# A change to a kernel

A Trainium2 kernel in raw Bass. Each change is traced through the code before it is run; then its result is given, and at the end why.

## The inputs

The reference program's inputs, by name, type and shape:

~~~text
x: float32 [8, 128, 128]
cond_512: float32 [8, 64]
L0_cond_W_dec: float32 [64, 3870]
L0_cond_b_dec: float32 [3870]
L0_cond_V: float32 [30, 128]
L0_ffn_q_w: float32 [128, 128]
L0_ffn_q_b: float32 [128]
L0_ffn_k_w: float32 [128, 64]
L0_ffn_k_b: float32 [64]
L0_ffn_v_w: float32 [128, 64]
L0_ffn_v_b: float32 [64]
L0_ffn_o_w: float32 [128, 128]
L0_ffn_o_b: float32 [128]
L0_ffn_router_w: float32 [128, 8]
L0_ffn_router_b: float32 [8]
L0_ffn_w1: float32 [8, 128, 256]
L0_ffn_b1: float32 [8, 256]
L0_ffn_w2: float32 [8, 256, 128]
L0_ffn_b2: float32 [8, 128]
L1_cond_k_aff_w: float32 [128, 64]
L1_cond_k_aff_b: float32 [128]
L1_cond_k_w: float32 [128, 128]
L1_cond_k_b: float32 [128]
L1_cond_o_aff_w: float32 [128, 64]
L1_cond_o_aff_b: float32 [128]
L1_cond_o_w: float32 [128, 128]
L1_cond_o_b: float32 [128]
L1_ffn_router_w: float32 [8, 128]
L1_ffn_w1: float32 [8, 128, 512]
L1_ffn_w2: float32 [8, 512, 128]
~~~

## The kernel

This version passes the check below. Parts that the changes do not touch are left out, as marked.

~~~python
from contextlib import ExitStack
import concourse.bass as bass
from concourse import mybir
BATCH, SEQ, D = 8, 128, 128
TOK = BATCH * SEQ
HALF = 512
HALVES = TOK // HALF
PER_HALF = HALF // SEQ
COND = 64
RANK = 30
HEADS, KPH = 16, 4
GROUPS = HEADS // 4
E = 8
CHUNKS = (256 // 128, 512 // 128)
H1, D1 = 16, D // 16
NEAR = H1 // 2 + 1
MOE_SCALE = 0.3
DEMOD_EPS = 1e-8
TOP_EPS = 1e-8
F32 = mybir.dt.float32
FR = mybir.dt.float32r
F16 = mybir.dt.float16
ALU = mybir.AluOpType
ACT = mybir.ActivationFunctionType
AX = mybir.AxisListType
def columns(*fields):
    at, found = 0, {}
    for name, width in fields:
        found[name] = (at, at + width)
        at += width
    return found, at
COND_AT, COND_W = columns(("wdec", RANK * D), ("ubias", 128), ("cond", BATCH), ("kaff", D), ("oaff", D))
QKV = 3 * HEADS * KPH
PROJ_AT, PROJ_W = columns(("vt", 128), ("w", QKV), ("bias", QKV), ("one", 1), ("mq", 1), ("mk", 1), ("vrep", 128))
CONST_AT, CONST_W = columns(
    ("ident", 128), ("wk", D), ("wk_t", D), ("wo_t", D), ("kb", D), ("ow", GROUPS * D), ("rw0", E), ("rw1", E),
    ("rb", BATCH * E), ("rank", BATCH * E), ("b1", E * CHUNKS[0]), ("ob0", 1), ("ob1", 1))
JOBS = [(layer, e, half) for layer in range(2) for e in range(E) for half in range(HALVES)]
CHUNK_LIST = [(j, fc) for j, (layer, _, _) in enumerate(JOBS) for fc in range(CHUNKS[layer])]
FIRST_CHUNK = {j: c for c, (j, fc) in enumerate(CHUNK_LIST) if fc == 0}
END_CHUNK = {j: c + 1 for c, (j, fc) in enumerate(CHUNK_LIST)}
JOBS_PER_LAYER = E * HALVES
WARM_UP = 14
LAG = 2
def program(nc, cond_pack, proj_pack, x_t, const_pack, sel_pack, w_layer0, w_layer1, out):
    with ExitStack() as ctx:
        def sb(name, shape, dt=F32):
            return ctx.enter_context(nc.sbuf_tensor(name, shape, dt))
        def sem(name):
            return ctx.enter_context(nc.semaphore(name))
        bank = [ctx.enter_context(nc.psum_tensor(f"bank{i}", [128, 512], F32)) for i in range(8)]
        early = sb("early", [128, COND_W])
        condp = early[0:COND + 1, :]
        ao = early[:, 0:GROUPS * TOK].rearrange("p (g n) -> p g n", g=GROUPS)
        projp = sb("projp", [128, PROJ_W])
        g = sb("g", [128, 3, 512])
        cbs = sb("cbs", [128, 2, 512])
        xT = sb("xT", [128, TOK])
        const = sb("const", [128, CONST_W])
        selp = sb("selp", [16, E * 128 + 128])
        raw = sb("raw", [128, 2, 1024])
        def C(name):
            a, b = CONST_AT[name]
            return const[:, a:b]
        def PP(name):
            a, b = PROJ_AT[name]
            return projp[:, a:b]
        def CP(name):
            a, b = COND_AT[name]
            return condp[:, a:b]
        ones32 = sb("ones32", [128, 32])
        eps = sb("eps", [128, 1])
        ident16 = sb("ident16", [128, 128], F16)
        sel = sb("sel", [16, E * 128], FR)
        urep = sb("urep", [128, BATCH, 4, 32])
        ubias = sb("ubias", [128, 8])
        wfull = sb("wfull", [128, QKV])
        wc = sb("wc", [128, QKV], FR)
        wst = sb("wst", [128, 2, 512], FR)
        vst = sb("vst", [128, 128], FR)
        ts = sb("ts", [128, TOK], FR)
        hi16 = sb("hi16", [128, 2, 512], F16)
        kop = sb("kop", [128, GROUPS, TOK], F16)
        val = sb("val", [128, BATCH, 512])
        qop = sb("qop", [128, 2, 512], F16)
        negm = sb("negm", [128, 2, GROUPS, 128], F16)
        probs = sb("probs", [128, 2, 4, 512])
        rz = sb("rz", [128, 512])
        newton = sb("newton", [128, 512])
        xhs = sb("xhs", [128, TOK])
        mo = sb("mo", [128, TOK])
        mo_hi = sb("mo_hi", [128, TOK], FR)
        mo_lo = sb("mo_lo", [128, TOK], FR)
        w_hi = sb("w_hi", [128, 3 * 1024], FR)
        w_lo = sb("w_lo", [128, 3 * 1024], FR)
        g_hi = sb("g_hi", [128, 3, 512], FR)
        g_lo = sb("g_lo", [128, 3, 512], FR)
        weighted = sb("weighted", [128, 2, 512])
        acc = xT
        x1 = sb("x1", [128, TOK])
        rt = sb("rt", [128, 8, BATCH, E])
        rs = sb("rs", [128, 8, BATCH, 1])
        parts = sb("parts", [128, BATCH, 2 * E], FR)
        comb_t = sb("comb_t", [16, HALVES, HALF], FR)
        style = sb("style", [128, 2, BATCH])
        style2 = sb("style2", [128, 2, BATCH])
        wsq = sb("wsq", [128, 2, D])
        demod = sb("demod", [128, 2, BATCH])
        wmod = sb("wmod", [128, BATCH, D])
        kx2 = val[:, 0:4, :].rearrange("p a b -> p (a b)").rearrange("p (b c) -> p b c", b=BATCH)
        gram = val[:, 4:6, :].rearrange("p t (s h) -> p t s h", s=H1)
        amat = val[:, 6:8, :].rearrange("p i (t s h) -> p i t s h", t=2, s=H1)
        dots = early[:, 0:2 * NEAR * D]
        att_t = early[:, 2 * NEAR * D:2 * NEAR * D + 2 * SEQ].rearrange("p (i c) -> p i c", i=2)
        diag = probs[:, 0, 0:2, :].rearrange("p a b -> p (a b)").rearrange("p (b c) -> p b c", b=BATCH)
        prod = probs[:, :, :, :].rearrange("p i a b -> p i (a b)")
        small = sb("small", [128, 2, 2, 2, H1])
        def view(t, first, dims):
            a = t[:, ...] if not isinstance(t, bass.AP) else t
            return bass.AP(tensor=a.tensor, offset=a.offset + first, ap=[list(a.ap[0]), *[list(x) for x in dims]])
        ld_proj, ld_cond, ld_x, ld_const = sem("ld_proj"), sem("ld_cond"), sem("ld_x"), sem("ld_const")
        ld_w = [sem("ld_w_even"), sem("ld_w_odd")]
        stored = sem("stored")
        zeros_made, consts_made = sem("zeros_made"), sem("consts_made")
        wstack_mm, wstack_done = sem("wstack_mm"), sem("wstack_done")
        u_mm, u_done = sem("u_mm"), sem("u_done")
        demod_mm, demod_read, diag_done = sem("demod_mm"), sem("demod_read"), sem("diag_done")
        wmod_mm, wmod_done, wsq_done, val_clear = sem("wmod_mm"), sem("wmod_done"), sem("wsq_done"), sem("val_clear")
        t_mm, t_hi, t_done = sem("t_mm"), sem("t_hi"), sem("t_done")
        proj_mm, k_hi, k_done, v_done, hs_done = sem("proj_mm"), sem("k_hi"), sem("k_done"), sem("v_done"), sem("hs_done")
        q_mm, q_hi, s1_mm, mx_done = sem("q_mm"), sem("q_hi"), sem("s1_mm"), sem("mx_done")
        negm_mm, q_done, s2_mm, exp_done = sem("negm_mm"), sem("q_done"), sem("s2_mm"), sem("exp_done")
        av_mm, log_done, inv_done, ao_done = sem("av_mm"), sem("log_done"), sem("inv_done"), sem("ao_done")
        mo_mm, mo_done, mo_split = sem("mo_mm"), sem("mo_done"), sem("mo_split")
        rt_mm, rt_sub, rt_exp, parts_done = sem("rt_mm"), sem("rt_sub"), sem("rt_exp"), sem("parts_done")
        parts_tr, comb_done, b2_mm, acc_init = sem("parts_tr"), sem("comb_done"), sem("b2_mm"), sem("acc_init")
        w_done, h_mm, gelu_done, hi_done, lo_done, y_mm = (
            sem("w_done"), sem("h_mm"), sem("gelu_done"), sem("hi_done"), sem("lo_done"), sem("y_mm"))
        cb_mm, cb_read, weighted_done, acc_done, x1_done = (
            sem("cb_mm"), sem("cb_read"), sem("weighted_done"), sem("acc_done"), sem("x1_done"))
        kx_dup = sem("kx_dup")
        kx_mm, kx_done, sub_done, soft_exp, a_done, prod_near, prod_far = (
            sem("kx_mm"), sem("kx_done"), sem("sub_done"), sem("soft_exp"), sem("a_done"), sem("prod_near"), sem("prod_far"))
        att_mm, att_read = sem("att_mm"), sem("att_read")
        out_done, mo_tile, mo_tile_read, acc_zero = sem("out_done"), sem("mo_tile"), sem("mo_tile_read"), sem("acc_zero")
        dve_chain, pool_chain = sem("dve_chain"), sem("pool_chain")
        block = ctx.enter_context(nc.Block())
        def weight_slot(k):
            return 512 * (k % 6) if k < E else 1024 * ((k - E + 1) % 3)
        def slot_free(k):
            if k < E:
                return k - 6 if k >= 6 else None
            return {0: 3, 1: 5, 2: 7}.get(k - E, k - 3)
        UNITS = [(kind, half, i) for half in range(HALVES)
                 for kind, n in (("k", GROUPS), ("v", half), ("hs", 1)) for i in range(n)]
        PROJ_BANKS = [3, 4, 5, 6, 7]
        def unit_free(u):
            kind = UNITS[u][0]
            n = sum(1 for x in UNITS[:u + 1] if x[0] == kind)
            return {"k": k_done, "v": v_done, "hs": hs_done}[kind], n
        @block.sync
        def _(sp):
            sp.dma_start(condp, cond_pack[:]).then_inc(ld_cond, 16)
            sp.dma_start(projp[:], proj_pack[:]).then_inc(ld_proj, 16)
            sp.dma_start(xT[:], x_t[:]).then_inc(ld_x, 16)
            sp.dma_start(const[:], const_pack[:]).then_inc(ld_const, 16)
            sp.dma_start(selp[:], sel_pack[:]).then_inc(ld_const, 16)
            for k in range(2 * E):
                if k >= 2:
                    sp.wait_ge(w_done, k - 1)
                layer, e = divmod(k, E)
                w = (w_layer0, w_layer1)[layer]
                width = 2 * CHUNKS[layer] * 128
                sp.dma_start(raw[:, k % 2, 0:width], w[:, e, :]).then_inc(ld_w[k % 2], 16)
            for half in range(HALVES):
                sp.wait_ge(out_done, half + 1)
                sp.dma_start(out[:, half * HALF:(half + 1) * HALF],
                             xhs[:, half * HALF:(half + 1) * HALF]).then_inc(stored, 16)
            sp.wait_ge(stored, 16 * HALVES)
        @block.tensor
        def _(pe):
            def mm(dst, lhs, rhs, start=True, stop=True, **kw):
                return nc.tensor.matmul(dst, lhs, rhs, start=start, stop=stop, **kw)
            pe.wait_ge(zeros_made, 1)
            for _ in range(WARM_UP):
                mm(bank[7][:], negm[:, 0, 0, :], negm[:, 0, :, :].rearrange("p g t -> p (g t)"))
            pe.wait_ge(ld_cond, 16)
            cond = CP("cond")
            a = COND_AT["wdec"][0]
            for k in range(RANK):
                mm(bank[0][:, 8 * k:8 * k + 8], condp[:, a + D * k:a + D * (k + 1)], cond)
            mm(bank[0][:, 240:248], CP("ubias"), cond)
            mm(bank[0][:, 248:256], CP("kaff"), cond)
            mm(bank[0][:, 256:264], CP("oaff"), cond).then_inc(u_mm, 1)
            pe.wait_ge(ld_proj, 16)
            mm(bank[3][:, 0:QKV], PP("vt"), PP("w")).then_inc(wstack_mm, 1)
            pe.wait_ge(u_done, 1)
            pe.wait_ge(ld_x, 16)
            for b in range(BATCH):
                m = mm(bank[1 + b // PER_HALF][:, SEQ * (b % PER_HALF):SEQ * (b % PER_HALF + 1)],
                       urep[:, b, :, :].rearrange("p a b -> p (a b)"), xT[:, SEQ * b:SEQ * (b + 1)])
                if b % PER_HALF == PER_HALF - 1:
                    m.then_inc(t_mm, 1)
            pe.wait_ge(wstack_done, 1)
            for u, (kind, half, i) in enumerate(UNITS):
                if u == 0 or UNITS[u - 1][1] != half:
                    pe.wait_ge(t_done, half + 1)
                if u >= len(PROJ_BANKS):
                    pe.wait_ge(*unit_free(u - len(PROJ_BANKS)))
                dst = bank[PROJ_BANKS[u % len(PROJ_BANKS)]]
                tokens = slice(half * HALF, (half + 1) * HALF)
                if kind == "k":
                    m = mm(dst[:], wst[:, 1, 128 * i:128 * (i + 1)], ts[:, tokens])
                elif kind == "v":
                    for b in range(BATCH):
# ... lines 216 to 219 left out
            def queries(b):
                if b >= 2:
                    pe.wait_ge(q_done, b - 1)
                for G in range(GROUPS):
                    m = mm(bank[1 + b % 2][:, 128 * G:128 * (G + 1)], wst[:, 0, 128 * G:128 * (G + 1)],
                           ts[:, SEQ * b:SEQ * (b + 1)], start=G == 0, stop=False, skip_group_check=True)
                m.then_inc(q_mm, 1)
            def first_scores(b, r):
                if b >= 1:
                    pe.wait_ge(exp_done, 4 * (b - 1) + r + 1)
                rows = slice(32 * r, 32 * r + 8)
                for G in range(GROUPS):
                    m = mm(bank[3 + r][:, 128 * G:128 * (G + 1)], hi16[rows, b % 2, 128 * G:128 * (G + 1)],
                           kop[rows, G, SEQ * b:SEQ * (b + 1)], tile_position=(32 * r, 0))
                m.then_inc(s1_mm, 1)
            queries(0)
# ... lines 236 to 240 left out
            def minus_max(b):
                pe.wait_ge(mx_done, 4 * (b + 1))
                for G in range(GROUPS):
                    m = mm(bank[1 + b % 2][:, 128 * G:128 * (G + 1)], negm[:, b % 2, G, :], ident16[:],
                           start=False, stop=G == GROUPS - 1, skip_group_check=True)
                m.then_inc(negm_mm, 1)
            def sums(b, G):
                cols = slice(128 * G, 128 * (G + 1))
                for r in range(4):
                    h = 4 * G + r
                    mm(bank[7][32 * r:32 * r + 32, cols], val[:, b, 32 * h:32 * h + 32],
                       probs[:, b % 2, r, cols], tile_position=(0, 32 * r))
                for r in range(4):
                    m = mm(bank[0][32 * r:32 * r + 32, cols], ones32[:],
                           probs[:, b % 2, r, cols], tile_position=(0, 32 * r))
                if G == GROUPS - 1:
                    m.then_inc(av_mm, 1)
            def output_projection(half):
                pe.wait_ge(ao_done, PER_HALF * (half + 1))
                for G in range(GROUPS):
                    a = CONST_AT["ow"][0] + D * G
                    m = mm(bank[1 + half][:], const[:, a:a + D], ao[:, G, half * HALF:(half + 1) * HALF],
                           start=G == 0, stop=G == GROUPS - 1)
                m.then_inc(mo_mm, 1)
            minus_max(0)
            for b in range(BATCH):
# ... lines 267 to 269 left out
                for r in range(4):
                    rows = slice(32 * r, 32 * r + 32)
                    for G in range(GROUPS):
                        m = mm(bank[3 + r][:, 128 * G:128 * (G + 1)], kop[rows, G, SEQ * b:SEQ * (b + 1)],
                               qop[rows, b % 2, 128 * G:128 * (G + 1)], tile_position=(32 * r, 0))
                    m.then_inc(s2_mm, 1)
                if b + 1 < BATCH:
                    pe.wait_ge(q_hi, b + 2)
                if b + 1 < BATCH:
                    for r in range(4):
                        first_scores(b + 1, r)
                if b >= 1:
                    pe.wait_ge(ao_done, b)
                else:
                    pe.wait_ge(v_done, 1)
                pe.wait_ge(exp_done, 4 * (b + 1))
                sums(b, 0)
                sums(b, 1)
                sums(b, 2)
                if b + 1 < BATCH:
                    minus_max(b + 1)
                else:
                    output_projection(0)
                sums(b, 3)
            output_projection(1)
            pe.wait_ge(wsq_done, 2)
            for w in range(2):
                m = mm(bank[3][:, 8 * w:8 * w + 8], wsq[:, w, :], style2[:, w, :])
            m.then_inc(demod_mm, 1)
            def route(layer):
                for half in range(HALVES):
                    if layer == 0:
                        pe.wait_ge(mo_done, half + 1)
                    else:
                        pe.wait_ge(mo_tile_read, PER_HALF * (half + 1))
                    if layer == 0 and half == 0:
                        pe.wait_ge(ao_done, BATCH)
                    for t in range(half * PER_HALF, (half + 1) * PER_HALF):
                        m = mm(bank[0][:, E * t:E * (t + 1)], mo[:, SEQ * t:SEQ * (t + 1)], C(f"rw{layer}"))
                m.then_inc(rt_mm, 1)
                if layer == 0:
                    pe.wait_ge(diag_done, 1)
                    for b in range(BATCH):
                        m = mm(bank[5 + b // PER_HALF][:, SEQ * (b % PER_HALF):SEQ * (b % PER_HALF + 1)],
                               C("wk"), diag[:, b, :])
                    m.then_inc(wmod_mm, 1)
                pe.wait_ge(parts_done, layer + 1)
                for half in range(HALVES):
                    for t in range(PER_HALF):
                        m = nc.tensor.transpose(bank[(0, 7)[half]][0:16, 128 * t:128 * (t + 1)],
                                                parts[:, half * PER_HALF + t, :].bitcast(F32), C("ident"))
                    m.then_inc(parts_tr, 1)
                if layer == 0:
# ... lines 323 to 325 left out
            def slots(k, first, count):
                base = weight_slot(k) + 128 * first
                return slice(base, base + 128 * count)
# ... lines 329 to 360 left out
            def experts(layer):
                first, end = FIRST_CHUNK[layer * JOBS_PER_LAYER], END_CHUNK[(layer + 1) * JOBS_PER_LAYER - 1]
                pe.wait_ge(mo_split, HALVES * (layer + 1))
                pe.wait_ge(comb_done, HALVES * (layer + 1))
                pe.wait_ge(wmod_done, 1)
                for c in range(first, end + LAG):
                    if c < end:
                        first_product(c)
                    if c - LAG >= first:
                        second_product(c - LAG)
# ... lines 371 to 380 left out
            def output(b):
                pe.wait_ge(att_read, b + 1)
                if b >= 2:
                    pe.wait_ge(mo_tile_read, b - 1)
                mm(bank[5 + b % 2][:, 0:SEQ], C("wo_t"), att_t[:, b % 2, :]).then_inc(mo_tile, 1)
            for b in range(BATCH):
                if b >= 2:
                    pe.wait_ge(att_read, b - 1)
                pe.wait_ge(prod_near, b + 1)
                for s in range(H1):
                    if s == NEAR:
                        pe.wait_ge(prod_far, b + 1)
                    m = mm(bank[3 + b % 2][:, 0:128], prod[:, b % 2, 128 * s:128 * (s + 1)], C("ident"),
                           start=s == 0, stop=s == H1 - 1)
                m.then_inc(att_mm, 1)
                if b >= 1:
                    output(b - 1)
            output(BATCH - 1)
            route(1)
            experts(1)
        @block.scalar
        def _(act):
            def activate(dst, src, func, **kw):
                return nc.scalar.activation(dst, src, func, **kw)
            for b in range(BATCH):
                if b % PER_HALF == 0:
                    act.wait_ge(t_mm, b // PER_HALF + 1)
                activate(ts[:, SEQ * b:SEQ * (b + 1)],
                         bank[1 + b // PER_HALF][:, SEQ * (b % PER_HALF):SEQ * (b % PER_HALF + 1)],
                         ACT.Identity, bias=ubias[:, b:b + 1]).then_inc(t_hi, 1)
            nk = 0
            for u, (kind, half, i) in enumerate(UNITS):
                src = bank[PROJ_BANKS[u % len(PROJ_BANKS)]][:]
                if kind == "hs":
                    continue
                act.wait_ge(proj_mm, u + 1)
                if kind == "k":
                    if nk >= 2:
                        act.wait_ge(k_done, nk - 1)
                    activate(hi16[:, nk % 2, :], src, ACT.Copy).then_inc(k_hi, 1)
                    nk += 1
                else:
                    act.wait_ge(val_clear, 1)
                    activate(val[:].rearrange("p b (h c) -> p (b h) c", h=HEADS)[:, :, 0:KPH],
                             src.rearrange("p (n c) -> p n c", c=KPH), ACT.Copy).then_inc(v_done, 1)
            def query_parts(b):
                act.wait_ge(q_mm, b + 1)
                if b < 2:
                    act.wait_ge(k_done, GROUPS * HALVES)
                else:
                    act.wait_ge(q_done, b - 1)
                activate(hi16[:, b % 2, :], bank[1 + b % 2][:], ACT.Copy).then_inc(q_hi, 1)
            def inverse_sums(b):
                act.wait_ge(av_mm, b + 1)
                if b >= 1:
                    act.wait_ge(ao_done, b)
                activate(rz[:], bank[0][:], ACT.Ln).then_inc(log_done, 1)
                act.wait_ge(log_done, b + 1)
                activate(rz[:], rz[:], ACT.Exp, scale=-1.0).then_inc(inv_done, 1)
            nc.scalar.preload_act_table_set("natural_log_exp_and_others")
            query_parts(0)
            for b in range(BATCH):
# ... lines 443 to 446 left out
                for r in range(4):
                    act.wait_ge(s2_mm, 4 * b + r + 1)
                    if b >= 2 and r == 0:
                        act.wait_ge(av_mm, b - 1)
                    activate(probs[:, b % 2, r, :], bank[3 + r][:], ACT.Exp,
                             scale=float(KPH) ** -0.5).then_inc(exp_done, 1)
            inverse_sums(BATCH - 1)
            def soft(q):
                act.wait_ge(sub_done, q + 1)
                pair = amat[:, q % 2, :, :, :].rearrange("p t s h -> p (t s h)")
                activate(pair, pair, ACT.Exp, scale=float(D1) ** -0.5).then_inc(soft_exp, 1)
            def block_output(b):
                act.wait_ge(mo_tile, b + 1)
                activate(mo[:, SEQ * b:SEQ * (b + 1)], bank[5 + b % 2][:, 0:SEQ],
                         ACT.Identity, scale=demod[:, 1, b:b + 1], bias=C("ob1")).then_inc(mo_tile_read, 1)
            def routing(layer):
                act.wait_ge(rt_sub, layer + 1)
                activate(rt[:, 1, :, :], rt[:, 0, :, :], ACT.Exp).then_inc(rt_exp, 1)
            def experts(layer):
                for c in range(FIRST_CHUNK[layer * JOBS_PER_LAYER], END_CHUNK[(layer + 1) * JOBS_PER_LAYER - 1]):
                    j, fc = CHUNK_LIST[c]
                    _, e, half = JOBS[j]
                    act.wait_ge(h_mm, c + 1)
                    if c >= 3:
                        act.wait_ge(lo_done, c - 2)
                    if layer == 0:
                        a = CONST_AT["b1"][0] + CHUNKS[0] * e + fc
                        activate(g[:, c % 3, :], bank[1 + c % 3][:], ACT.Gelu, bias=const[:, a:a + 1]).then_inc(gelu_done, 1)
                    else:
                        activate(g[:, c % 3, :], bank[1 + c % 3][:], ACT.Gelu).then_inc(gelu_done, 1)
                    act.wait_ge(gelu_done, c + 1)
                    if c >= 3:
                        act.wait_ge(y_mm, c - 2)
                    activate(g_hi[:, c % 3, :], g[:, c % 3, :], ACT.Copy).then_inc(hi_done, 1)
                    if fc == 0:
                        act.wait_ge(cb_mm, j + 1)
                        if j >= 2:
                            act.wait_ge(weighted_done, j - 1)
                        activate(cbs[:, j % 2, :], bank[5 + j % 2][:], ACT.Copy).then_inc(cb_read, 1)
            for half in range(HALVES):
                act.wait_ge(mo_mm, half + 1)
                activate(mo[:, half * HALF:(half + 1) * HALF], bank[1 + half][:], ACT.Identity,
                         bias=C("ob0")).then_inc(mo_done, 1)
            act.wait_ge(demod_mm, 1)
            activate(demod[:].rearrange("p w b -> p (w b)"), bank[3][:, 0:2 * BATCH], ACT.Sqrt, bias=eps[:]).then_inc(demod_read, 1)
            routing(0)
            act.wait_ge(wmod_mm, 1)
            for b in range(BATCH):
                ins = activate(wmod[:, b, :], bank[5 + b // PER_HALF][:, SEQ * (b % PER_HALF):SEQ * (b % PER_HALF + 1)],
                               ACT.Copy, scale=style[:, 0, b:b + 1])
            ins.then_inc(wmod_done, 1)
            experts(0)
            for half in range(HALVES):
                act.wait_ge(kx_done, half + 1)
                rows = kx2[:, half * PER_HALF:(half + 1) * PER_HALF, :]
                activate(rows[:, :, 128:256], rows[:, :, 0:128], ACT.Copy).then_inc(kx_dup, 1)
                if half == 0:
                    soft(0)
            for b in range(BATCH):
                if b % 2 == 0 and b + 2 < BATCH:
                    soft(b // 2 + 1)
                act.wait_ge(att_mm, b + 1)
                if b >= 2:
                    act.wait_ge(mo_tile, b - 1)
                activate(att_t[:, b % 2, :], bank[3 + b % 2][:, 0:128], ACT.Copy,
                         scale=style[:, 1, b:b + 1]).then_inc(att_read, 1)
                if b >= 1:
                    block_output(b - 1)
            block_output(BATCH - 1)
            routing(1)
            experts(1)
        @block.vector
        def _(dve):
            v = nc.vector
            linked = [0]
            def link(ins):
                ins.then_inc(dve_chain, 1)
                linked[0] += 1
                dve.wait_ge(dve_chain, linked[0])
            v.memset(negm[:], 0.0).then_inc(zeros_made, 1)
            v.memset(urep[:], 0.0)
            v.memset(ones32[:], 1.0)
            link(v.memset(wst[:].bitcast(F32), 0.0))
            dve.wait_ge(u_mm, 1)
            for blk in range(4):
                v.tensor_copy(urep[:, :, blk, 0:RANK], view(bank[0], 0, [[1, BATCH], [8, RANK]]))
            v.tensor_copy(ubias[:], bank[0][:, 240:248])
            link(v.tensor_copy(style[:].rearrange("p w b -> p (w b)"), bank[0][:, 248:264]))
            v.tensor_tensor(style2[:], style[:], style[:], ALU.mult).then_inc(u_done, 1)
            dve.wait_ge(ld_proj, 16)
            dve.wait_ge(wstack_mm, 1)
            link(v.tensor_tensor(wfull[:], bank[3][:, 0:QKV], PP("bias"), ALU.add))
            v.tensor_copy(wc[:], wfull[:])
            link(v.tensor_copy(vst[:], PP("vrep")))
            for rows in (slice(32, 64), slice(96, 128)):
                v.tensor_tensor(vst[rows, :], PP("vrep")[rows, :], vst[rows, :].bitcast(F32), ALU.subtract)
                ins = v.tensor_tensor(wc[rows, :], wfull[rows, :], wc[rows, :].bitcast(F32), ALU.subtract)
            link(ins)
            for w in range(2):
                v.tensor_copy(view(wst[:, w, :], 0, [[32, HEADS], [4, 4], [1, KPH]]),
                              view(wc[:], 64 * w, [[KPH, HEADS], [0, 4], [1, KPH]]).bitcast(F32))
            v.tensor_copy(view(wst[:, 1, :], 16, [[32, HEADS]]), PP("one").to_broadcast([128, HEADS])).then_inc(wstack_done, 1)
            for b in range(BATCH):
                dve.wait_ge(t_hi, PER_HALF * (b // PER_HALF + 1))
                cols = slice(SEQ * b, SEQ * (b + 1))
                ins = v.scalar_tensor_tensor(
                    ts[64:128, cols], bank[1 + b // PER_HALF][64:128, SEQ * (b % PER_HALF):SEQ * (b % PER_HALF + 1)],
                    ubias[64:128, b:b + 1], ts[64:128, cols].bitcast(F32), ALU.add, ALU.subtract)
                if b % PER_HALF == PER_HALF - 1:
                    ins.then_inc(t_done, 1)
            nk = 0
            for u, (kind, half, i) in enumerate(UNITS):
                src = bank[PROJ_BANKS[u % len(PROJ_BANKS)]][:]
                tokens = slice(half * HALF, (half + 1) * HALF)
                if kind == "k":
                    nk += 1
                    dve.wait_ge(k_hi, nk)
                    v.scalar_tensor_tensor(kop[:, i, tokens], hi16[:, (nk - 1) % 2, :], PP("mk"), src,
                                           ALU.mult, ALU.add).then_inc(k_done, 1)
                elif kind == "hs":
                    dve.wait_ge(proj_mm, u + 1)
# ... lines 568 to 570 left out
            v.tensor_copy(sel[:], selp[:, 0:E * 128])
            v.tensor_copy(ident16[:], C("ident")).then_inc(consts_made, 1)
            def normalise(b):
                dve.wait_ge(inv_done, b + 1)
                link(v.tensor_tensor(newton[:], bank[0][:], rz[:], ALU.mult))
                link(v.scalar_tensor_tensor(newton[:], newton[:], 2.0, rz[:], ALU.subtract, ALU.mult))
                v.scalar_tensor_tensor(ao[:, :, SEQ * b:SEQ * (b + 1)], bank[7][:].rearrange("p (g s) -> p g s", g=GROUPS),
                                       -1.0, newton[:].rearrange("p (g s) -> p g s", g=GROUPS),
                                       ALU.mult, ALU.mult).then_inc(ao_done, 1)
            for b in range(BATCH):
                for r in range(4):
# ... lines 582 to 588 left out
                dve.wait_ge(q_hi, b + 1)
                v.scalar_tensor_tensor(qop[:, b % 2, :], hi16[:, b % 2, :], PP("mq"), bank[1 + b % 2][:],
                                       ALU.mult, ALU.add).then_inc(q_done, 1)
                if b >= 1:
                    normalise(b - 1)
# ... lines 594 to 596 left out
            for b in range(BATCH):
                ins = v.tensor_scalar(diag[:, b, :], C("ident"), demod[:, 0, b:b + 1], None, ALU.mult)
            ins.then_inc(diag_done, 1)
            def split_output(layer):
                for half in range(HALVES):
                    tokens = slice(half * HALF, (half + 1) * HALF)
                    if layer == 0:
                        dve.wait_ge(mo_done, half + 1)
                    else:
                        dve.wait_ge(mo_tile_read, PER_HALF * (half + 1))
                    link(v.tensor_copy(mo_hi[:, tokens], mo[:, tokens]))
                    v.tensor_tensor(mo_lo[:, tokens], mo[:, tokens], mo_hi[:, tokens].bitcast(F32),
                                    ALU.subtract).then_inc(mo_split, 1)
            def routing(layer):
                wide = [128, BATCH, E]
                logits, p, one, key, two, rest = (rt[:, i, :, :] for i in (2, 1, 3, 4, 5, 6))
                top, inv, most, second, total = (rs[:, i, :, :] for i in (0, 1, 2, 3, 4))
                src = bank[0][:, 0:BATCH * E].rearrange("p (t e) -> p t e", t=BATCH)
                rank = C("rank").rearrange("p (t e) -> p t e", t=BATCH)
                def pick(dst, values, largest):
                    link(v.tensor_tensor(key, values, largest.to_broadcast(wide), ALU.is_equal))
                    link(v.tensor_tensor(key, key, rank, ALU.mult))
                    link(v.tensor_reduce(most, key, AX.X, ALU.max))
                    link(v.tensor_tensor(dst, key, most.to_broadcast(wide), ALU.is_equal))
# ... lines 621 to 629 left out
                link(v.tensor_reduce(top, p, AX.X, ALU.max))
                pick(one, p, top)
                link(v.scalar_tensor_tensor(rest, one, -2.0, p, ALU.mult, ALU.add))
                link(v.tensor_reduce(second, rest, AX.X, ALU.max))
# ... lines 634 to 651 left out
            def weigh(j):
                dve.wait_ge(y_mm, END_CHUNK[j])
                dve.wait_ge(cb_read, j + 1)
                if j >= 2:
                    dve.wait_ge(acc_done, j - 1)
                v.tensor_tensor(weighted[:, j % 2, :], bank[(4, 7)[j % 2]][:], cbs[:, j % 2, :],
                                ALU.mult).then_inc(weighted_done, 1)
            def experts(layer):
                first, end = FIRST_CHUNK[layer * JOBS_PER_LAYER], END_CHUNK[(layer + 1) * JOBS_PER_LAYER - 1]
                for c in range(first, end + LAG):
                    if c < end:
                        dve.wait_ge(hi_done, c + 1)
                        if c >= 3:
                            dve.wait_ge(y_mm, c - 2)
                        v.tensor_tensor(g_lo[:, c % 3, :], g[:, c % 3, :], g_hi[:, c % 3, :].bitcast(F32),
                                        ALU.subtract).then_inc(lo_done, 1)
                    d = c - LAG
                    if first <= d and END_CHUNK[CHUNK_LIST[d][0]] == d + 1:
                        weigh(CHUNK_LIST[d][0])
# ... lines 671 to 673 left out
            for half in range(HALVES):
                tokens = slice(half * HALF, (half + 1) * HALF)
                dve.wait_ge(acc_done, JOBS_PER_LAYER)
                v.scalar_tensor_tensor(x1[:, tokens], acc[:, tokens], MOE_SCALE, xhs[:, tokens],
                                       ALU.mult, ALU.add).then_inc(x1_done, 1)
            def keys(half):
                dve.wait_ge(kx_mm, half + 1)
                v.tensor_tensor(kx2[:, half * PER_HALF:(half + 1) * PER_HALF, 0:128],
                                bank[1 + half][:].rearrange("p (t c) -> p t c", t=PER_HALF),
                                view(C("kb"), 0, [[0, PER_HALF], [1, 128]]), ALU.add).then_inc(kx_done, 1)
            def scores(q):
                i = q % 2
# ... lines 686 to 699 left out
                v.tensor_tensor(amat[:, i, :, :, :], gram[:, :, :, 0:H1],
                                view(small[:, i, 0, :, :], 0, [[H1, 2], [0, H1], [1, H1]]),
                                ALU.subtract).then_inc(sub_done, 1)
            def weights(q):
# ... lines 704 to 708 left out
                v.tensor_tensor(amat[:, i, :, :, :], amat[:, i, :, :, :],
                                view(small[:, i, 1, :, :], 0, [[H1, 2], [0, H1], [1, H1]]), ALU.mult).then_inc(a_done, 1)
                dve.wait_ge(a_done, q + 1)
                for b in (2 * q, 2 * q + 1):
                    if b >= 2:
                        dve.wait_ge(att_mm, b - 1)
                    v.tensor_tensor(prod[:, b % 2, 0:NEAR * 128].rearrange("p (s h d) -> p s h d", s=NEAR, h=H1),
                                    view(amat[:, i, b % 2, :, :], 0, [[H1, NEAR], [1, H1], [0, D1]]),
                                    view(kx2[:, b, :], 0, [[D1, NEAR], [D1, H1], [1, D1]]), ALU.mult).then_inc(prod_near, 1)
            keys(0)
            scores(0)
# ... lines 720 to 732 left out
        def _(pool):
            p = nc.gpsimd
            p.memset(val[:], 0.0).then_inc(val_clear, 1)
            def split_weights(k):
                if k >= 2 * E:
                    return
                width = 2 * CHUNKS[k // E] * 128
                pool.wait_ge(ld_w[k % 2], 16 * (k // 2 + 1))
                if slot_free(k) is not None:
                    pool.wait_ge(y_mm, END_CHUNK[slot_free(k) * HALVES + HALVES - 1])
                at = slice(weight_slot(k), weight_slot(k) + width)
                p.tensor_copy(w_hi[:, at], raw[:, k % 2, 0:width]).then_inc(pool_chain, 1)
                pool.wait_ge(pool_chain, k + 1)
                p.tensor_tensor(w_lo[:, at], raw[:, k % 2, 0:width], w_hi[:, at].bitcast(F32),
                                ALU.subtract).then_inc(w_done, 1)
            def accumulate(j):
                half = JOBS[j][2]
                tokens = slice(half * HALF, (half + 1) * HALF)
                pool.wait_ge(weighted_done, j + 1)
                if j >= 1:
                    pool.wait_ge(acc_done, j)
                p.tensor_tensor(acc[:, tokens], acc[:, tokens], weighted[:, j % 2, :], ALU.add).then_inc(acc_done, 1)
            def layer_of_experts(layer):
                for e in range(E):
                    k = layer * E + e
                    if layer == 0 and e in (1, 2, 4, 6):
                        split_weights({1: 6, 2: 7, 4: 8, 6: 9}[e])
                    elif layer == 1:
                        split_weights(k + 2)
                    for half in range(HALVES):
                        accumulate(k * HALVES + half)
            for k in range(6):
                split_weights(k)
                if k == 0:
                    pool.wait_ge(ld_const, 32)
                    for w, name in enumerate(("wk_t", "wo_t")):
                        p.tensor_tensor(wsq[:, w, :], C(name), C(name), ALU.mult).then_inc(wsq_done, 1)
            pool.wait_ge(acc_init, HALVES)
            layer_of_experts(0)
            pool.wait_ge(x1_done, HALVES)
            p.memset(acc[:], 0.0).then_inc(acc_zero, 1)
            for b in range(BATCH):
                i = b % 2
                pool.wait_ge(a_done, b // 2 + 1)
                if b >= 2:
                    pool.wait_ge(att_mm, b - 1)
                p.tensor_tensor(prod[:, i, NEAR * 128:].rearrange("p (s h d) -> p s h d", s=H1 - NEAR, h=H1),
                                view(amat[:, b // 2 % 2, b % 2, :, :], H1 * NEAR, [[H1, H1 - NEAR], [1, H1], [0, D1]]),
                                view(kx2[:, b, :], D1 * (H1 - 1), [[-D1, H1 - NEAR], [D1, H1], [1, D1]]),
                                ALU.mult).then_inc(prod_far, 1)
            pool.wait_ge(acc_zero, 1)
            layer_of_experts(1)
def kernel(**inputs):
    import numpy as np
    import concourse.bacc as bacc
    from concourse.bass_utils import run_bass_kernel_spmd
    t = {k: np.asarray(v) for k, v in inputs.items()}
    f32 = np.float32
    cond = np.ones((COND + 1, BATCH), f32)
    cond[:COND] = t["cond_512"].T
    wdec = np.concatenate([t["L0_cond_W_dec"], t["L0_cond_b_dec"][None]], 0).reshape(COND + 1, D + 1, RANK)
    ubias = np.zeros((COND + 1, 4, 32), f32)
    ubias[:, :, :RANK] = wdec[:, D, None, :]
    ubias[COND, :, RANK] = 1.0
    kaff = np.concatenate([t["L1_cond_k_aff_w"].T, t["L1_cond_k_aff_b"][None]], 0)
    oaff = np.concatenate([t["L1_cond_o_aff_w"].T, t["L1_cond_o_aff_b"][None]], 0)
    cond_pack = np.concatenate([wdec[:, :D].transpose(0, 2, 1).reshape(COND + 1, RANK * D),
                                ubias.reshape(COND + 1, 128), cond, kaff, oaff], 1)
    V = t["L0_cond_V"]
    vrep = np.zeros((4, 32, D), f32)
    vrep[:, :RANK] = V[None]
    vrep = vrep.reshape(128, D)
    def first_columns(q):
        return q.reshape(-1, HEADS, 2 * KPH)[:, :, :KPH].reshape(-1, HEADS * KPH)
    w_qkv = np.concatenate([first_columns(t["L0_ffn_q_w"]), t["L0_ffn_k_w"], t["L0_ffn_v_w"]], 1)
    bias = np.zeros((4, 32, QKV), f32)
    bias[:, RANK] = np.concatenate([first_columns(t["L0_ffn_q_b"][None]), t["L0_ffn_k_b"][None], t["L0_ffn_v_b"][None]], 1)
    row = np.arange(128) % 32
    mq = np.where((row >= 8) & (row < 16), -1.0, 0.0).astype(f32)[:, None]
    mk = np.where((row < 16) & (row % 8 >= 4), -1.0, 0.0).astype(f32)[:, None]
    one = np.zeros((128, 1), f32)
    one[RANK] = 1.0
    proj_pack = np.concatenate([vrep.T, w_qkv, bias.reshape(128, QKV), one, mq, mk, vrep], 1)
    ow = np.zeros((4, 32, GROUPS, D), f32)
    for G in range(GROUPS):
        for r in range(4):
            h = 4 * G + r
            ow[r, :4, G] = t["L0_ffn_o_w"][4 * h:4 * h + 4]
    rank = np.tile(np.arange(E, 0, -1).astype(f32), (128, BATCH))
    const_pack = np.concatenate([
        np.eye(128, dtype=f32), t["L1_cond_k_w"], t["L1_cond_k_w"].T, t["L1_cond_o_w"].T,
        np.tile(t["L1_cond_k_b"], (128, 1)), ow.reshape(128, GROUPS * D),
        t["L0_ffn_router_w"], t["L1_ffn_router_w"].T, np.tile(t["L0_ffn_router_b"], (128, BATCH)), rank,
        t["L0_ffn_b1"].reshape(E * CHUNKS[0], 128).T, t["L0_ffn_o_b"][:, None], t["L1_cond_o_b"][:, None]], 1)
    sel = np.zeros((2, E, E, 128), f32)
    for e in range(E):
        sel[:, e, e] = 1.0
    sel_pack = np.concatenate([sel.reshape(16, E * 128), np.tile(t["L0_ffn_b2"], (2, 1))], 1)
    def expert_weights(w1, w2, chunks):
        return np.concatenate([w1.transpose(1, 0, 2), w2.reshape(E, chunks, 128, D).transpose(2, 0, 1, 3)
                               .reshape(128, E, chunks * D)], 2)
    arrays = {
        "cond_pack": cond_pack, "proj_pack": proj_pack, "x_t": t["x"].reshape(TOK, D).T,
        "const_pack": const_pack, "sel_pack": sel_pack,
        "w_layer0": expert_weights(t["L0_ffn_w1"], t["L0_ffn_w2"], CHUNKS[0]),
# ... lines 838 to 841 left out
    for name, a in arrays.items():
        a = np.ascontiguousarray(a)
        feed[f"in_{name}"] = a
        args.append(nc.dram_tensor(f"in_{name}", a.shape, mybir.dt.from_np(a.dtype), kind="ExternalInput").ap())
    args.append(nc.dram_tensor("out_t", (D, TOK), F32, kind="ExternalOutput").ap())
    program(nc, *args)
    r = run_bass_kernel_spmd(nc, [feed], core_ids=[0])
    return np.ascontiguousarray(r.results[0]["out_t"].T).reshape(BATCH, SEQ, D)
~~~

## The check

Each version is built for the chip and then run in the instruction-level simulator with its race detector on. The run must end, and the outputs must be finite and agree with the reference within bounds. A version can fail by a data race, a semaphore race, a deadlock, NaN or inf, wrong values, a read of memory that it has not written, or a refusal by the build. The simulator fills memory that was never written with NaN and refuses most reads of bytes that still belong to an earlier tile.

## Change 1, to the kernel above

~~~diff
--- before.py
+++ after.py
@@ -29,9 +29,10 @@
         found[name] = (at, at + width)
         at += width
     return found, at
-COND_AT, COND_W = columns(("wdec", RANK * D), ("ubias", 128), ("cond", BATCH), ("kaff", D), ("oaff", D))
+ROWS = 32
+COND_AT, COND_W = columns(("cond", ROWS), ("ubias", 128), ("kaff", D), ("oaff", D), ("wdec", ROWS * D))
 QKV = 3 * HEADS * KPH
-PROJ_AT, PROJ_W = columns(("vt", 128), ("w", QKV), ("bias", QKV), ("one", 1), ("mq", 1), ("mk", 1), ("vrep", 128))
+PROJ_AT, PROJ_W = columns(("vt", 128), ("w", QKV), ("bias", QKV), ("one", 1), ("mq", 1), ("mk", 1), ("vrep", 128), ("ident", 128))
 CONST_AT, CONST_W = columns(
     ("ident", 128), ("wk", D), ("wk_t", D), ("wo_t", D), ("kb", D), ("ow", GROUPS * D), ("rw0", E), ("rw1", E),
     ("rb", BATCH * E), ("rank", BATCH * E), ("b1", E * CHUNKS[0]), ("ob0", 1), ("ob1", 1))
@@ -72,7 +73,9 @@
         eps = sb("eps", [128, 1])
         ident16 = sb("ident16", [128, 128], F16)
         sel = sb("sel", [16, E * 128], FR)
-        urep = sb("urep", [128, BATCH, 4, 32])
+        probs = sb("probs", [128, 2, 4, 512])
+        urows = probs[:, 0, 0:2, :].rearrange("p a b -> p (a b)")
+        urep = sb("urep", [128, BATCH, 4, ROWS])
         ubias = sb("ubias", [128, 8])
         wfull = sb("wfull", [128, QKV])
         wc = sb("wc", [128, QKV], FR)
@@ -84,7 +87,6 @@
         val = sb("val", [128, BATCH, 512])
         qop = sb("qop", [128, 2, 512], F16)
         negm = sb("negm", [128, 2, GROUPS, 128], F16)
-        probs = sb("probs", [128, 2, 4, 512])
         rz = sb("rz", [128, 512])
         newton = sb("newton", [128, 512])
         xhs = sb("xhs", [128, TOK])
@@ -123,7 +125,8 @@
         stored = sem("stored")
         zeros_made, consts_made = sem("zeros_made"), sem("consts_made")
         wstack_mm, wstack_done = sem("wstack_mm"), sem("wstack_done")
-        u_mm, u_done = sem("u_mm"), sem("u_done")
+        u_mm, u_rows, u_tr, u_done = sem("u_mm"), sem("u_rows"), sem("u_tr"), sem("u_done")
+        style_mm, ubias_done, style_done = sem("style_mm"), sem("ubias_done"), sem("style_done")
         demod_mm, demod_read, diag_done = sem("demod_mm"), sem("demod_read"), sem("diag_done")
         wmod_mm, wmod_done, wsq_done, val_clear = sem("wmod_mm"), sem("wmod_done"), sem("wsq_done"), sem("val_clear")
         t_mm, t_hi, t_done = sem("t_mm"), sem("t_hi"), sem("t_done")
@@ -185,15 +188,23 @@
             for _ in range(WARM_UP):
                 mm(bank[7][:], negm[:, 0, 0, :], negm[:, 0, :, :].rearrange("p g t -> p (g t)"))
             pe.wait_ge(ld_cond, 16)
-            cond = CP("cond")
             a = COND_AT["wdec"][0]
-            for k in range(RANK):
-                mm(bank[0][:, 8 * k:8 * k + 8], condp[:, a + D * k:a + D * (k + 1)], cond)
-            mm(bank[0][:, 240:248], CP("ubias"), cond)
-            mm(bank[0][:, 248:256], CP("kaff"), cond)
-            mm(bank[0][:, 256:264], CP("oaff"), cond).then_inc(u_mm, 1)
+            for n in range(2):
+                for c in range(4):
+                    m = mm(bank[1 + n][32 * c:32 * c + 32, :], CP("cond"),
+                           condp[:, a + D * (8 * c + 4 * n):a + D * (8 * c + 4 * n + 4)], tile_position=(0, 32 * c))
+                m.then_inc(u_mm, 1)
+            cond = CP("cond")[:, 0:BATCH]
+            mm(bank[0][:, 0:8], CP("ubias"), cond)
+            mm(bank[0][:, 8:16], CP("kaff"), cond)
+            mm(bank[0][:, 16:24], CP("oaff"), cond).then_inc(style_mm, 1)
             pe.wait_ge(ld_proj, 16)
             mm(bank[3][:, 0:QKV], PP("vt"), PP("w")).then_inc(wstack_mm, 1)
+            for k in range(8):
+                if k % 4 == 0:
+                    pe.wait_ge(u_rows, k // 4 + 1)
+                nc.tensor.transpose(bank[4 + k // 4][:, 128 * (k % 4):128 * (k % 4 + 1)],
+                                    urows[:, 128 * k:128 * (k + 1)], PP("ident")).then_inc(u_tr, 1)
             pe.wait_ge(u_done, 1)
             pe.wait_ge(ld_x, 16)
             for b in range(BATCH):
@@ -293,6 +304,7 @@
                 sums(b, 3)
             output_projection(1)
             pe.wait_ge(wsq_done, 2)
+            pe.wait_ge(style_done, 1)
             for w in range(2):
                 m = mm(bank[3][:, 8 * w:8 * w + 8], wsq[:, w, :], style2[:, w, :])
             m.then_inc(demod_mm, 1)
@@ -402,6 +414,9 @@
         def _(act):
             def activate(dst, src, func, **kw):
                 return nc.scalar.activation(dst, src, func, **kw)
+            act.wait_ge(u_mm, 2)
+            activate(urows[:, 512:1024], bank[2][:], ACT.Copy).then_inc(u_rows, 1)
+            act.wait_ge(ubias_done, 1)
             for b in range(BATCH):
                 if b % PER_HALF == 0:
                     act.wait_ge(t_mm, b // PER_HALF + 1)
@@ -524,18 +539,22 @@
                 linked[0] += 1
                 dve.wait_ge(dve_chain, linked[0])
             v.memset(negm[:], 0.0).then_inc(zeros_made, 1)
-            v.memset(urep[:], 0.0)
             v.memset(ones32[:], 1.0)
             link(v.memset(wst[:].bitcast(F32), 0.0))
             dve.wait_ge(u_mm, 1)
-            for blk in range(4):
-                v.tensor_copy(urep[:, :, blk, 0:RANK], view(bank[0], 0, [[1, BATCH], [8, RANK]]))
-            v.tensor_copy(ubias[:], bank[0][:, 240:248])
-            link(v.tensor_copy(style[:].rearrange("p w b -> p (w b)"), bank[0][:, 248:264]))
-            v.tensor_tensor(style2[:], style[:], style[:], ALU.mult).then_inc(u_done, 1)
+            v.tensor_copy(urows[:, 0:512], bank[1][:]).then_inc(u_rows, 1)
             dve.wait_ge(ld_proj, 16)
             dve.wait_ge(wstack_mm, 1)
             link(v.tensor_tensor(wfull[:], bank[3][:, 0:QKV], PP("bias"), ALU.add))
+            dve.wait_ge(u_tr, 8)
+            for blk in range(4):
+                for n in range(2):
+                    ins = v.tensor_copy(urep[:, :, blk, :].rearrange("p b (c k) -> p b c k", c=4)[:, :, :, 4 * n:4 * n + 4],
+                                        view(bank[4 + n], 0, [[1, BATCH], [32, 4], [128, 4]]))
+            ins.then_inc(u_done, 1)
+            v.tensor_copy(ubias[:], bank[0][:, 0:8]).then_inc(ubias_done, 1)
+            link(v.tensor_copy(style[:].rearrange("p w b -> p (w b)"), bank[0][:, 8:24]))
+            v.tensor_tensor(style2[:], style[:], style[:], ALU.mult).then_inc(style_done, 1)
             v.tensor_copy(wc[:], wfull[:])
             link(v.tensor_copy(vst[:], PP("vrep")))
             for rows in (slice(32, 64), slice(96, 128)):
@@ -788,16 +807,18 @@
     from concourse.bass_utils import run_bass_kernel_spmd
     t = {k: np.asarray(v) for k, v in inputs.items()}
     f32 = np.float32
-    cond = np.ones((COND + 1, BATCH), f32)
-    cond[:COND] = t["cond_512"].T
+    cond = np.zeros((COND + 1, ROWS), f32)
+    cond[:COND, :BATCH] = t["cond_512"].T
+    cond[COND, :BATCH] = 1.0
     wdec = np.concatenate([t["L0_cond_W_dec"], t["L0_cond_b_dec"][None]], 0).reshape(COND + 1, D + 1, RANK)
     ubias = np.zeros((COND + 1, 4, 32), f32)
     ubias[:, :, :RANK] = wdec[:, D, None, :]
     ubias[COND, :, RANK] = 1.0
     kaff = np.concatenate([t["L1_cond_k_aff_w"].T, t["L1_cond_k_aff_b"][None]], 0)
     oaff = np.concatenate([t["L1_cond_o_aff_w"].T, t["L1_cond_o_aff_b"][None]], 0)
-    cond_pack = np.concatenate([wdec[:, :D].transpose(0, 2, 1).reshape(COND + 1, RANK * D),
-                                ubias.reshape(COND + 1, 128), cond, kaff, oaff], 1)
+    by_rank = np.zeros((COND + 1, ROWS, D), f32)
+    by_rank[:, :RANK] = wdec[:, :D].transpose(0, 2, 1)
+    cond_pack = np.concatenate([cond, ubias.reshape(COND + 1, 128), kaff, oaff, by_rank.reshape(COND + 1, ROWS * D)], 1)
     V = t["L0_cond_V"]
     vrep = np.zeros((4, 32, D), f32)
     vrep[:, :RANK] = V[None]
@@ -812,7 +833,7 @@
     mk = np.where((row < 16) & (row % 8 >= 4), -1.0, 0.0).astype(f32)[:, None]
     one = np.zeros((128, 1), f32)
     one[RANK] = 1.0
-    proj_pack = np.concatenate([vrep.T, w_qkv, bias.reshape(128, QKV), one, mq, mk, vrep], 1)
+    proj_pack = np.concatenate([vrep.T, w_qkv, bias.reshape(128, QKV), one, mq, mk, vrep, np.eye(128, dtype=f32)], 1)
     ow = np.zeros((4, 32, GROUPS, D), f32)
     for G in range(GROUPS):
         for r in range(4):
~~~

### Trace

1. The hunks, in order.
 - Packing: `COND_AT` is reordered with `cond` 32 wide and `wdec` 32·D. `PROJ_AT` gains `ident`. `ROWS = 32`.
 - SBUF: `probs` is allocated earlier and `urows` aliases `probs[:, 0, 0:2, :]` (1024 columns). `urep` keeps its shape.
 - Semaphores: `u_rows`, `u_tr`, `style_mm`, `ubias_done` and `style_done` are added.
 - Tensor engine: 8 column-tiled products go into banks 1 and 2, three small ones into bank 0, and 8 transposes into banks 4 and 5. A `style_done` wait is added before the demodulation product.
 - Scalar engine: bank 2 is copied to `urows[:, 512:1024]`, then `ubias_done` is awaited.
 - Vector engine: the `urep` memset is removed, bank 1 is copied to `urows[:, 0:512]`, and `urep`, `ubias`, `style` and `style2` are made later.
 - Host: `cond` is padded with zeros, `by_rank` is padded to 32 ranks, and an identity is appended.

2. Do the widths agree? `COND_W` is 32+128+128+128+4096 = 4512. The host concatenates cond, ubias, kaff, oaff and by_rank in that order, so the fields match. `ao` needs 4·1024 = 4096 columns of `early`, which fits. `PROJ_W` grows by 128, matched by `np.eye`. Together the growth is 280 + 128 columns, about 1.6 KiB per partition. The widths agree.

3. Is the rank index right? For n=0, c=0 the moving operand starts at `a + D*0` and covers ranks 0 to 3 (512 columns, one bank), written to partitions 0:32 of bank 1. For n=1, c=3 the ranks are 28 to 31, on partitions 96:128 of bank 2. So row 32c+b, column 128j+d of bank 1+n holds rank 8c+4n+j. Transpose k=4n+j puts it at `bank[4+n][d, 128j+32c+b]`. The vector view `[[1, BATCH], [32, 4], [128, 4]]` reads offset b+32c+128j into `urep[:, b, blk, 8c+4n+j]`. Every rank from 0 to 31 is covered exactly once, with ranks 30 and 31 zero from the padding. That also replaces the removed memset.

4. Are unwritten bytes read? The 32 stationary columns fill all 32 partitions of each column tile, and columns 8 to 31 of `cond` are zeros. All 128 partitions of banks 1 and 2 are therefore finite. `urows` is written over all 1024 columns by the two copies. Whether each part is written before it is read depends on the waits, examined in step 6.

5. Are the operands legal? The column tiles (0, 32c) have outputs starting at partition 32c, as the Trainium skill's TensorE page requires. Each output is 512 fp32, one bank. The transposes are fp32 in and fp32 out to PSUM, with the identity in SBUF after `ld_proj` is awaited. The scalar and vector copies read different banks, 2 and 1. No operand is out of place.

6. What does the wait on `u_rows` prove? The writers are two different engines:
 - vector: `v.tensor_copy(urows[:, 0:512], bank[1][:]).then_inc(u_rows, 1)`, after `dve.wait_ge(u_mm, 1)`;
 - scalar: `activate(urows[:, 512:1024], bank[2][:], ACT.Copy).then_inc(u_rows, 1)`, after `act.wait_ge(u_mm, 2)`.
 The reader is `if k % 4 == 0: pe.wait_ge(u_rows, k // 4 + 1)`. At k=0 it needs value 1, then transposes `urows[:, 0:128]`, and k=1 to 3 go on to column 512. At k=4 it needs value 2. At k=7 it reads columns 896:1024.
 Value 2 needs both increments, so the second half is safe. Value 1 is reached by either increment alone.

7. Could something else order the vector increment before the scalar one? The scalar queue's first instruction waits only on `u_mm` at 2, and nothing in that queue before the copy waits on the vector engine. The vector copy sits behind `link(v.memset(wst[:].bitcast(F32), 0.0))` and `u_mm` at 1. On the tensor side, `zeros_made` comes from the first memset only, so it does not cover the `wst` memset or the copy. `ld_cond` and `ld_proj` are loads. `wstack_mm` is the tensor engine's own increment. Products 0 to 7 do not wait on the vector copy, since n=1 writes bank 2 rather than bank 1.
 No chain orders the two. The scalar copy may raise `u_rows` to 1 while `urows[:, 0:512]` is still unwritten or being written, and the transposes at k=0 to 3 would then run. In the likely timing the vector copy goes first, as `u_mm` reaches 1 four products earlier, but that is timing and not a guarantee.

8. Is `style_mm` a gap, since nothing in the printed lines waits on it? The vector reads of `bank[0][:, 0:8]` and `[:, 8:24]` follow `dve.wait_ge(u_tr, 8)`. The bank 0 products are issued before the transposes, and the Trainium skill's TensorE page says MATMULs complete in program order. The eighth transpose therefore covers them. No gap here.

9. Are the PSUM reuses ordered? The `t` products overwrite banks 1 and 2 after `u_done`, which follows `u_tr` 8, which follows `u_rows` 2, hence both copies. Banks 4 and 5 are read before `u_done`, and the projection follows it. Bank 3 is read into `wfull` before `u_done`. `sums` writes bank 0 long after the vector reads. All ordered.

10. Are the moved results covered? The scalar `ubias` reads follow `ubias_done`. `style2` reaches the tensor engine through `style_done`. The scalar reads of `style` follow `demod_mm`, hence `style_done`, through `diag_done` and `wmod_mm`. The exponentials overwrite `urows` only after `s2_mm`, behind the transposes on the tensor queue.

11. Could it hang? The vector's wait on `u_tr` 8 needs `u_rows` 2 and `wstack_mm`, neither of which waits on anything later in the vector queue. No cycle is visible.

12. Weighing: the layout, the banks and the late results hold. The one fault is the wait for `u_rows` at 1, which two unordered increments on different engines can meet, while the data it guards belongs to just one of them. The stale read of `urows[:, 0:512]` is its possible consequence, and values would probably be right in the simulated timing. The forecast is that the race detector objects to the semaphore itself first.

Verdict before the run: it fails with a semaphore race (chance of passing: 6 in 100).

### Result

The version failed with a semaphore race.

~~~text
SemaphoreRace: Activation (I-1974) increments semaphore 112:u_rows from 1 to 2 and is not ordered after PE (I-124)'s wait for it >= 1, which can be met by DVE (I-2885) (incremented it to 1) and also by this update: on hardware the wait may pass after either.
~~~

## Trying a fix

Steps 6 and 7 found this fault. In the message, PE (I-124) is the k=0 wait for `u_rows` at 1, DVE (I-2885) raised it to 1, and Activation (I-1974) raised it to 2. Each half needs its own semaphore, which leaves the copies concurrent.

~~~diff
--- before.py
+++ after.py
@@ -126,5 +126,6 @@
         zeros_made, consts_made = sem("zeros_made"), sem("consts_made")
         wstack_mm, wstack_done = sem("wstack_mm"), sem("wstack_done")
-        u_mm, u_rows, u_tr, u_done = sem("u_mm"), sem("u_rows"), sem("u_tr"), sem("u_done")
+        u_mm, u_tr, u_done = sem("u_mm"), sem("u_tr"), sem("u_done")
+        u_rows = [sem("u_rows_low"), sem("u_rows_high")]
         style_mm, ubias_done, style_done = sem("style_mm"), sem("ubias_done"), sem("style_done")
         demod_mm, demod_read, diag_done = sem("demod_mm"), sem("demod_read"), sem("diag_done")
@@ -203,5 +204,5 @@
             for k in range(8):
                 if k % 4 == 0:
-                    pe.wait_ge(u_rows, k // 4 + 1)
+                    pe.wait_ge(u_rows[k // 4], 1)
                 nc.tensor.transpose(bank[4 + k // 4][:, 128 * (k % 4):128 * (k % 4 + 1)],
                                     urows[:, 128 * k:128 * (k + 1)], PP("ident")).then_inc(u_tr, 1)
@@ -416,5 +417,5 @@
                 return nc.scalar.activation(dst, src, func, **kw)
             act.wait_ge(u_mm, 2)
-            activate(urows[:, 512:1024], bank[2][:], ACT.Copy).then_inc(u_rows, 1)
+            activate(urows[:, 512:1024], bank[2][:], ACT.Copy).then_inc(u_rows[1], 1)
             act.wait_ge(ubias_done, 1)
             for b in range(BATCH):
@@ -543,5 +544,5 @@
             link(v.memset(wst[:].bitcast(F32), 0.0))
             dve.wait_ge(u_mm, 1)
-            v.tensor_copy(urows[:, 0:512], bank[1][:]).then_inc(u_rows, 1)
+            v.tensor_copy(urows[:, 0:512], bank[1][:]).then_inc(u_rows[0], 1)
             dve.wait_ge(ld_proj, 16)
             dve.wait_ge(wstack_mm, 1)
~~~

Each of the two semaphores now has one increment, from the one engine that writes the half awaited, so neither wait can be met by another update. The tensor engine still awaits both before `u_tr` reaches 8, so the later reuse of banks 1 and 2 stays ordered. One semaphore is added, with 256 in the hardware. The remaining risk is a second fault in the new products or transposes that this one hid; the printed waits show none. Chance of passing: 91 in 100.

The patched version passed the check.

The run confirms that one semaphore per half satisfies the race detector and keeps the values within bounds; the patched version was not run on a chip. The patch cures the fault. It adds no wait, keeps the two copies unordered and lets transposes 0 to 3 start before the second half is written, so no part of the change is given up. The price is one more semaphore. A semaphore per half is not the only cure, as the text before the run suggests: with one semaphore, a wait for 2 before k=0 would count both increments, but it would hold transposes 0 to 3 until the second half is written.

## Why change 1 failed

The message applies this rule: an increment that a wait did not count, and that can meet the wait in place of a counted one, races with it unless it is ordered after that wait, or after the increments that the wait counted. The scalar copy was ordered after neither.

Before the change there was no such handoff: the products went to bank 0, the tensor engine alone raised `u_mm`, once, and the vector engine alone read the result and raised `u_done`.

A chip can be harmed too: the architecture page says that engines run in parallel and synchronise only through semaphores. If the scalar copy finishes first, transposes 0 to 3 can read unwritten or half-written columns (not run).

The trace in hindsight. The forecast of a semaphore race was right. Steps 6 and 7 decided it: "Value 1 is reached by either increment alone", and no wait orders the two copies.

Step 7 also counts rightly that "`u_mm` reaches 1 four products earlier". The vector copy also waits for the linked `wst` memset, so the order inferred from that is only likely, as the step says.

The pass of the patched version agrees with the closed doubts on rank order, column tiles, bank reuse and the missing `style_mm` wait, as far as the simulator shows.

To carry over. When a change lets two engines increment one semaphore, check each wait below the full count: if an increment that the wait does not count can meet it in place of a counted one, then unless that increment is ordered after the wait, or after the increments that it counts, such a wait does not tell which producer has finished.
